# A change to a kernel

A Trainium2 kernel in raw Bass. Each change is traced through the code before it is run; then its result is given, and at the end why.

## The inputs

The reference program's inputs, by name, type and shape:

~~~text
x: float32 [8, 512, 256]
ctx_1024: float32 [8, 512, 256]
mask_Bx1xS2_bf1: bool [8, 1, 512]
L0_xattn_Wk: float32 [256, 256]
L0_xattn_bk: float32 [256]
L0_xattn_Wv: float32 [256, 256]
L0_xattn_bv: float32 [256]
L0_xattn_Wq: float32 [256, 256]
L0_xattn_bq: float32 [256]
L0_xattn_Wo: float32 [256, 256]
L0_xattn_bo: float32 [256]
L0_ffn_ln1_g: float32 [256]
L0_ffn_ln1_b: float32 [256]
L0_ffn_ln2_g: float32 [256]
L0_ffn_ln2_b: float32 [256]
L0_ffn_w_qkv: float32 [256, 768]
L0_ffn_w_o: float32 [256, 256]
L0_ffn_w_gate: float32 [256, 8]
L0_ffn_w1: float32 [8, 256, 1024]
L0_ffn_b1: float32 [8, 1024]
L0_ffn_w2: float32 [8, 1024, 256]
L0_ffn_b2: float32 [8, 256]
L1_xattn_Wq: float32 [256, 256]
L1_xattn_bq: float32 [256]
L1_xattn_Wk: float32 [256, 256]
L1_xattn_bk: float32 [256]
L1_xattn_Wv: float32 [256, 256]
L1_xattn_bv: float32 [256]
L1_ffn_w_gate: int32 [768, 256]
L1_ffn_w_up: int32 [768, 256]
L1_ffn_w_down: int32 [256, 768]
~~~

## The kernel

This version passes the check below. Parts that the changes do not touch are left out, as marked.

~~~python
import numpy as np
import concourse.bass as bass
from concourse import mybir
from contextlib import ExitStack
F32 = mybir.dt.float32
BF16 = mybir.dt.bfloat16
I32 = mybir.dt.int32
U8 = mybir.dt.uint8
U32 = mybir.dt.uint32
F16 = mybir.dt.float16
ALU = mybir.AluOpType
ACT = mybir.ActivationFunctionType
AX = mybir.AxisListType
ds = bass.ds
P = 128
B, S, D = 8, 512, 256
TT = S // P
DC = D // P
H, HD = 16, 16
HP = 32
GH = 4
NG = H // GH
G_ALL = B * NG
EPS = 1e-5
NEG = -1e30
E_N, FF = 8, 1024
FC = FF // P
NT = B * TT
TE = 256
CHOSEN = 2
TILES = CHOSEN * B * S // TE + E_N - 1
# ... lines 32 to 35 left out
NPART = 3
NTERM = 6
KM = NTERM * HD
K_MAX = KM + 1
K_EXP = KM + 1 + NPART
class Chain:
    def __init__(self, eng, sem):
        self.eng, self.sem, self.n = eng, sem, 0
# ... lines 44 to 47 left out
    def reset(self):
        self.eng.sem_clear(self.sem)
        self.n = 0
# ... lines 51 to 59 left out
def inverse_deviations(pool, c, mv, rstd, var_ready, rstd_ready, times):
    power, var, eps, own = c.half_power
    pool.memset(power[:], -0.5).then_inc(own, 1)
    pool.memset(eps[:], EPS).then_inc(own, 1)
    pool.wait_ge(own, 2)
    with pool.Fori(0, times) as k:
        pool.wait_ge(var_ready, k + 1)
        pool.tensor_tensor(var[:], mv[:, :, 1], eps[:], ALU.add).then_inc(own, 1)
        pool.wait_ge(own, k + 3)
# ... lines 69 to 72 left out
    def sb(self, name, shape, dt=F32):
        return self.stack.enter_context(self.nc.sbuf_tensor(f"{self.tag}_{name}", shape, dt))
    def ps(self, name, shape, dt=F32):
        return self.stack.enter_context(self.nc.psum_tensor(f"{self.tag}_{name}", shape, dt))
    def sem(self, name):
        self.sems.append(self.stack.enter_context(self.nc.semaphore(f"{self.tag}_{name}")))
        return self.sems[-1]
def phase_tokens(nc, c, stage, w, scr):
# ... lines 81 to 104 left out
    if stage == 2:
# ... lines 106 to 117 left out
        xfs = [c.sb(f"xfs{p}", [P, TT, 2, D], F16) for p in range(2)]
# ... lines 119 to 126 left out
    set_done = c.sem("set_done")
# ... lines 128 to 169 left out
    with nc.Block() as block:
        @block.sync
        def _(sp):
            for tile, src in consts:
                sp.dma_start(tile[:], src).then_inc(const_in, 16)
            def load(n, par):
                sp.wait_ge(x_used, n + 1)
                sp.dma_start(xin[par][:], scr["x_src"][ds(n, 1)].rearrange("o (t p) d -> p (o t) d", p=P)
                             ).then_inc(x_in[par], 16)
                if stage == 2:
                    sp.dma_start(y0[par][:], scr["y_src"][ds(n, 1)].rearrange("o (t p) d -> p (o t) d", p=P)
                                 ).then_inc(x_in[par], 16)
                sp.wait_ge(c_used, n + 1)
                if stage == 0:
                    src = scr["c_src"][ds(n, 1)].rearrange("o (c p) s -> p (o c) s", p=P)
                else:
                    src = scr["c_src"][ds(n * NG, NG)].rearrange("g p s -> p g s")
                sp.dma_start(cin[par][:], src).then_inc(c_in[par], 16)
# ... lines 188 to 191 left out
            def store(n, par):
# ... lines 193 to 198 left out
                if stage == 2:
                    sp.wait_ge(xfs_ready, n + 1)
                    sp.dma_start(scr["xfs"][ds(n, 1)].rearrange("o (t p) c -> p (o t) c", p=P),
                                 xfs[par][:].rearrange("p t r d -> p t (r d)")).then_inc(v_out[par], 16)
# ... lines 203 to 380 left out
        def _(act):
# ... lines 382 to 386 left out
            def project(n, par, k, scale, bias):
# ... lines 388 to 399 left out
                for u in range(DC):
                    act.copy(parts[par][:, k, 0, u, :], full[:, k, u, :]).then_inc(full_ready, 1)
            def transposed(n, par):
                act.wait_ge(tr_ps, n + 1)
                act.wait_ge(yT_used, n)
                if stage != 1:
                    act.copy(yT[:].rearrange("p c s -> p (c s)"), psT[:]).then_inc(yT_ready, 1)
# ... lines 407 to 410 left out
            def body(n, par):
# ... lines 412 to 419 left out
                    else:
                        act.wait_ge(y_ready, n + 1)
                        act.wait_ge(v_out[par], (n - par) * 8)
                        act.copy(xfs[par][:, :, 0, :], y[par][:]).then_inc(hi_ready, 1)
# ... lines 424 to 428 left out
                        act.copy(gT[:], psQ[0][0:E_N, :]).then_inc(gT_ready, 1)
# ... lines 430 to 515 left out
def phase_attention(nc, c, causal, scr):
    SLOTS = 8
    LA = 2
    U = GH * TT
    NP_BUF = 8
    K6 = [c.sb(f"K6_{s}", [K_EXP, GH, S], BF16) for s in range(SLOTS)]
    Q6 = [c.sb(f"Q6_{s}", [K_EXP, GH, S], BF16) for s in range(SLOTS)]
    V = [c.sb(f"V_{s}", [P, TT, GH * HP]) for s in range(SLOTS)]
# ... lines 524 to 541 left out
    psS = [psS_all[:, k] for k in range(NS)]
    rowc = c.sb("rowc", [1 + NPART, GH, S], BF16)
    psE = [c.ps(f"psE{k}", [P, S]) for k in range(NE)]
# ... lines 545 to 551 stand in the diff
    nparts_ready, nT_ps, nrow_ready = c.sem("nparts_ready"), c.sem("nT_ps"), c.sem("nrow_ready")
    nrow_in = [c.sem(f"nrow_in{s}") for s in range(2)]
    oT_ready, den_ps, on_ready, rc_ready = c.sem("oT_ready"), c.sem("den_ps"), c.sem("on_ready"), c.sem("rc_ready")
    one_set = c.sem("one_set")
    spread_ps, rcx_ready = c.sem("spread_ps"), c.sem("rcx_ready")
# ... lines 557 to 562 stand in the diff
        with eng.Fori(0, 3) as i:
            for s in range(1, SLOTS + 1):
                step(i * SLOTS + s, s % SLOTS)
        for G in range(3 * SLOTS + 1, G_ALL):
            step(G, G % SLOTS)
    def last_of(G, k):
        return isinstance(G, int) and G + k >= G_ALL
    n_set = 10 if causal else 6
    with nc.Block() as block:
        @block.gpsimd
        def _(pool):
# ... lines 574 to 578 left out
                               pattern=[[-1, P]], channel_multiplier=1).then_inc(set_done, 1)
            pool.affine_select(out=identb[:], in_=identb[:], compare_op=ALU.not_equal, fill=1.0, base=0,
                               pattern=[[-1, P]], channel_multiplier=1).then_inc(set_done, 1)
# ... lines 582 to 587 stand in the diff
                pool.affine_select(out=cmq[:], in_=cmq[:], compare_op=ALU.is_ge, fill=NEG, base=0,
                                   pattern=[[-1, P]], channel_multiplier=1).then_inc(set_done, 1)
                pool.affine_select(out=cmk[:], in_=cmk[:], compare_op=ALU.is_ge, fill=NEG, base=0,
# ... lines 591 to 593 left out
            with pool.Fori(0, G_ALL // 2) as i:
# ... lines 595 to 600 left out
        def _(sp):
            def load(G, s):
                if not (isinstance(G, int) and G < SLOTS):
                    sp.wait_ge(oT_ready, G - SLOTS + 1)
                g = s % NG
                blk, half = g // 2, g % 2
                row = (G - g) // 2 + blk if isinstance(G, int) else half_of(G - g) + blk
                at = 0
                for r in range(NPART):
                    m = NPART - r
                    src = scr["qk"][ds(row, 1), 0, 0:m].rearrange("o t (d e h) n -> (o t d) e (h n)", d=HD, e=2)
                    sp.dma_start(K6[s][at:at + m * HD].rearrange("p h n -> p (h n)"), src[:, half, :]
                                 ).then_inc(g_in[s], 16)
                    src = scr["qk"][ds(row, 1), 1, r].rearrange("o (d e h) n -> (o d) e (h n)", d=HD, e=2)
                    sp.dma_start(Q6[s][at:at + m * HD].rearrange("p h n -> p (h n)"),
                                 src[:, half, :].unsqueeze(0).to_broadcast([m, HD, GH * S])
                                 ).then_inc(g_in[s], 16)
                    at += m * HD
                b = (G - g) // NG if isinstance(G, int) else quarter_of(G - g)
                sp.dma_start(V[s][:], scr["v"][ds(b, 1), :, g * GH * HP:(g + 1) * GH * HP]
                             .rearrange("o (t p) c -> p (o t) c", p=P)).then_inc(g_in[s], 16)
                if not causal:
# ... lines 623 to 636 stand in the diff
                for r in range(NPART):
                    sp.dma_start(Q6[s][KM + 1 + r:KM + 2 + r, :, :],
                                 nrow[s % 2][r * GH:(r + 1) * GH, :]).then_inc(nrow_in[s % 2], 16)
            def result(G, s):
                sp.wait_ge(on_ready, 2 + G + 1)
# ... lines 642 to 650 stand in the diff
                if not last_of(G, SLOTS - 1):
                    load(G + SLOTS - 1, (s - 1) % SLOTS)
            steps(sp, 0, step)
# ... lines 654 to 663 stand in the diff
                h, t = j // TT, j % TT
                bank = psS[j % NS]
                n = (t + 1) * P if causal else S
                pe.wait_ge(s_free, G * U + j + 1)
                last = pe.matmul(bank[:, 0:n], Q6[s][0:K_MAX, h, t * P:(t + 1) * P], K6[s][0:K_MAX, h, 0:n],
                                 start=True, stop=not causal)
                if causal:
                    last = pe.matmul(bank[:, t * P:n], identb[:], cmq[:], start=False, stop=True)
                last.then_inc(s_ps, 1)
            def shifted(G, s, j):
                t, h = j // GH, j % GH
                bank = psE[j % NE]
                q0 = t * P if causal else 0
                if not (isinstance(G, int) and G == 0 and j < NE):
                    pe.wait_ge(p_ready, G * U + j + 1 - NE)
                last = pe.matmul(bank[:, 0:S - q0], K6[s][0:K_EXP, h, t * P:(t + 1) * P], Q6[s][0:K_EXP, h, q0:S],
                                 start=True, stop=not causal)
                if causal:
                    last = pe.matmul(bank[:, 0:P], identb[:], cmk[:], start=False, stop=True)
                last.then_inc(e_ps, 1)
            def weigh(G, s, j):
                t, h = j // GH, j % GH
                q0 = t * P if causal else 0
# ... lines 687 to 707 left out
            def spread(G, s):
# ... lines 709 to 713 left out
                                     rcx[s % 2][:, t * P:(t + 1) * P], ident[:],
                                     start=True, stop=True)
# ... lines 716 to 724 stand in the diff
                    first = True
                else:
                    first = False
                pe.wait_ge(nrow_in[s % 2], (G - s % 2) * 24 + 48)
                more = not last_of(G, LA)
# ... lines 730 to 735 stand in the diff
                    shifted(G, s, j)
                    if j >= 3:
                        weigh(G, s, j - 3)
                    elif j < 2 and not first:
                        weigh(G - 1, (s - 1) % SLOTS, U - 3 + 2 * j)
                        if j == 0:
                            weigh(G - 1, (s - 1) % SLOTS, U - 2)
                    if j == 4 and not first:
# ... lines 744 to 750 stand in the diff
            steps(pe, 0, step)
            G, s = G_ALL - 1, (G_ALL - 1) % SLOTS
# ... lines 753 to 757 left out
        def _(act):
            def evacuate(G, s):
                act.wait_ge(pv_done, G * U + U)
                act.wait_ge(on_ready, G + 1)
                act.copy(oT[s % 2][:], psO[:]).then_inc(oT_ready, 1)
            def step(G, s):
                for j in range(U):
                    t = j // GH
                    n = S - t * P if causal else S
                    act.wait_ge(e_ps, G * U + j + 1)
                    if not (isinstance(G, int) and G == 0 and j < NP_BUF):
                        act.wait_ge(pv_done, G * U + j + 1 - NP_BUF)
# ... lines 770 to 775 stand in the diff
        def _(dve):
            link = Chain(dve, dve_own)
            last = dve.memset(rowc[:], 1.0)
            if causal:
                link(last)
                last = dve.memset(rowc[0:1], 0.0)
            last.then_inc(rows_set, 1)
            def top(G, s, j):
                h, t = j // TT, j % TT
                n = (t + 1) * P if causal else S
                if not causal and j % 2 == 0:
                    return
                dve.wait_ge(s_ps, G * U + j + 1)
                if causal:
# ... lines 790 to 794 left out
            def shift_part(G, s, k):
                m = nm[s % NM_BUF]
                np_ = nparts[:].rearrange("p t (r h) -> p r t h", r=NPART)
                if k == 0:
                    dve.wait_ge(s_free, G * U + U + NS)
                    dve.wait_ge(nT_ps, G)
                    dve.tensor_copy(np_[:, 0], m[:]).then_inc(part_done, 1)
                    return
                dve.wait_ge(part_done, G * NPART + k)
                if k == 1:
                    dve.tensor_tensor(nr[:], m[:], np_[:, 0], ALU.subtract).then_inc(part_done, 1)
                elif k == 2:
                    dve.tensor_copy(np_[:, 1], nr[:]).then_inc(part_done, 1)
                else:
                    dve.tensor_tensor(np_[:, 2], nr[:], np_[:, 1], ALU.subtract).then_inc(nparts_ready, 1)
# ... lines 810 to 820 left out
                    dve.wait_ge(o_out[s % 2], (G - s % 2) * 8)
                dve.tensor_tensor(on[s % 2][:], oT[s % 2][:], psM[:], ALU.mult).then_inc(on_ready, 1)
# ... lines 823 to 831 stand in the diff
                for j in range(U):
                    if j in PART_AT and not last_of(G, 1):
                        shift_part(G + 1, (s + 1) % SLOTS, PART_AT.index(j))
                    if not last_of(G, LA):
                        top(G + LA, (s + LA) % SLOTS, j)
                    if j == 5 and not first:
# ... lines 838 to 844 stand in the diff
            invert(G_ALL - 1, (G_ALL - 1) % SLOTS)
            scale(G_ALL - 1, (G_ALL - 1) % SLOTS)
def phase_experts(nc, c, scr):
    w1h = c.sb("w1h", [P, E_N, 2, DC, FF], F16)
# ... lines 849 to 856 stand in the diff
    scan = [c.sb(f"scan{k}", [P, NT, E_N]) for k in range(2)]
    pos = c.sb("pos", [P, NT, E_N])
    tri, ones = c.sb("tri", [P, P], BF16), c.sb("ones", [P, P], BF16)
    NM = B * S // TE
    grid_i, grid = c.sb("grid_i", [P, NM], I32), c.sb("grid", [P, NM])
    tile_i, tile_f = c.sb("tile_i", [P, TILES], I32), c.sb("tile_f", [P, TILES])
    cmp = c.sb("cmp", [P, E_N, NM])
    cmp2 = c.sb("cmp2", [P, TILES, E_N])
# ... lines 865 to 868 left out
    emap_f, emap = c.sb("emap_f", [P, TILES]), c.sb("emap", [P, TILES], I32)
    slot_f, slot = c.sb("slot_f", [P, CHOSEN, NT]), c.sb("slot", [P, CHOSEN, NT], U32)
    gsel = c.sb("gsel", [P, CHOSEN, NT])
    identh = c.sb("identh", [P, P], F16)
    xt = [c.sb(f"xt{p}", [P, 2, 2 * D], F16) for p in range(2)]
    xT = [c.sb(f"xT{p}", [P, 2 * DC, TE], F16) for p in range(2)]
    b1 = [c.sb(f"b1_{p}", [P, FC]) for p in range(2)]
# ... lines 876 to 892 stand in the diff
        with eng.Fori(1, TILES // 2) as i:
            for q in range(2):
                body(i * 2 + q, q)
        if TILES % 2:
            body(TILES - 1, 0)
    with nc.Block() as block:
        @block.sync
# ... lines 900 to 905 stand in the diff
                        sp.wait_ge(w_ready, 2 * e + k - 1)
                    src = scr["w1"][e].rearrange("(c p) f -> p c f", p=P) if k == 0 else (
                        scr["w2"][e].rearrange("(c p) d -> p c d", p=P))
                    sp.dma_start(stage[k][:].rearrange("p (c f) -> p c f", c=DC if k == 0 else FC), src
                                 ).then_inc(w_in[k], 16)
            sp.wait_ge(slot_ready, 2)
            sp.dma_start(scr["slots"], slot[:]).then_inc(slot_out, 16)
            sp.dma_start(scr["gsel"], gsel[:]).then_inc(slot_out, 16)
            sp.wait_ge(xs_out, 16 * CHOSEN * NT)
            def load(s, q):
                e = sp.value_load(emap[0:1, ds(s, 1)], min_val=0, max_val=E_N - 1)
                if not (isinstance(s, int) and s < 2):
                    sp.wait_ge(x_ps, s - 1)
                    sp.wait_ge(h_free, (s - 1) * FC + 8)
                sp.dma_start(b1[q][:], scr["b1"][ds(e, 1)].rearrange("o p f -> p (o f)")).then_inc(xt_in[q], 16)
                sp.dma_start(xt[q][:], scr["xs"][ds(s * TE, TE)].rearrange("(h p) c -> p h c", p=P)
                             ).then_inc(xt_in[q], 16)
            def store(s, q):
                sp.wait_ge(y_free, s + 2)
                sp.dma_start(scr["ys"][ds(s * TE, TE)].rearrange("(h p) d -> p h d", p=P), yo[q][:]
                             ).then_inc(y_out[q], 16)
            def body(s, q):
                load(s, q)
# ... lines 929 to 931 left out
            store(TILES - 2, TILES % 2)
            store(TILES - 1, 1 - TILES % 2)
            sp.wait_ge(slot_out, 32)
            for q in range(2):
# ... lines 936 to 948 stand in the diff
            pool.iota(grid_i[:], pattern=[[TE, NM]], base=0, channel_multiplier=0).then_inc(set_done, 1)
            pool.iota(tile_i[:], pattern=[[1, TILES]], base=0, channel_multiplier=0).then_inc(set_done, 1)
            pool.wait_ge(set_done, 5)
            pool.affine_select(out=tri[:], in_=tri[:], compare_op=ALU.is_gt, fill=0.0, base=0,
                               pattern=[[1, P]], channel_multiplier=-1).then_inc(set_done, 1)
            pool.affine_select(out=identh[:], in_=identh[:], compare_op=ALU.not_equal, fill=1.0, base=0,
# ... lines 955 to 976 stand in the diff
            dve.wait_ge(gr_in, 16)
            dve.wait_ge(set_done, 9)
            rank, gate = gr[:, :, 1, :], gr[:, :, 0, :]
            dve.tensor_scalar(seld[:].rearrange("p (n e) -> p n e", e=E_N), rank, CHOSEN - 0.5, None, ALU.is_lt
                              ).then_inc(sel_ready, 1)
            dve.tensor_scalar(first[:], rank, 0.5, None, ALU.is_lt)
            link(dve.tensor_scalar(second[:], rank, 1.0, None, ALU.is_equal))
            dve.wait_ge(cum_ps, 1)
            a = 0
            link(dve.tensor_copy(scan[0][:].rearrange("p n e -> p (n e)"), psY[1][:, 0:NT * E_N]))
            step = 1
            while step < NT:
                dve.tensor_copy(scan[1 - a][:, 0:step, :], scan[a][:, 0:step, :])
                link(dve.tensor_tensor(scan[1 - a][:, step:, :], scan[a][:, step:, :], scan[a][:, 0:NT - step, :], ALU.add))
                a, step = 1 - a, step * 2
            link(dve.tensor_copy(count[:], scan[a][:, NT - 1, :]))
            link(dve.tensor_tensor(pos[:].rearrange("p n e -> p (n e)"), scan[a][:].rearrange("p n e -> p (n e)"),
                                   psY[1][:, 0:NT * E_N], ALU.subtract))
            link(dve.tensor_tensor(pos[:].rearrange("p n e -> p (n e)"), pos[:].rearrange("p n e -> p (n e)"),
                                   psY[0][:, 0:NT * E_N], ALU.add))
# ... lines 997 to 1006 left out
            link(dve.tensor_scalar(start[:], start[:], float(TE), None, ALU.mult))
            link(dve.tensor_tensor(pos[:], pos[:], start[:].unsqueeze(1).to_broadcast([P, NT, E_N]), ALU.add))
            for k, chosen in enumerate((first, second)):
# ... lines 1010 to 1013 left out
            dve.tensor_copy(slot[:], slot_f[:]).then_inc(slot_ready, 1)
            link(dve.tensor_tensor(cmp2[:], tile_f[:].unsqueeze(2).to_broadcast([P, TILES, E_N]),
                                   ends[z][:].unsqueeze(1).to_broadcast([P, TILES, E_N]), ALU.is_ge))
            link(dve.tensor_reduce(emap_f[:], cmp2[:], axis=AX.X, op=ALU.add))
            dve.tensor_scalar(emap[:], emap_f[:], float(E_N - 1), None, ALU.min).then_inc(slot_ready, 1)
            for e in range(E_N):
                for k, wh in enumerate((w1h, w2h)):
                    dve.wait_ge(hi_done, 2 * e + k + 1)
                    src = stage[k][:]
                    flat = wh[:, e].rearrange("p r c f -> p r (c f)")
                    dve.scalar_tensor_tensor(out=flat[:, 1, :], in0=src, scalar=WSCALE, in1=flat[:, 0, :],
                                             op0=ALU.mult, op1=ALU.subtract).then_inc(w_ready, 1)
            link.reset()
            def out_tile(s, q):
                dve.wait_ge(y_ps, s + 1)
                if not (isinstance(s, int) and s < 2):
                    dve.wait_ge(y_out[q], (s - q) * 8)
                dve.tensor_scalar(yo[q][:, 0, :], psY[0][:, 0:D], 1.0 / WSCALE, None, ALU.mult)
                dve.tensor_scalar(yo[q][:, 1, :], psY[1][:, 0:D], 1.0 / WSCALE, None, ALU.mult)
                dve.drain().then_inc(y_free, 1)
            dve.sem_inc(y_free, 1)
            def body(s, q):
                if not (isinstance(s, int) and s < 2):
                    dve.wait_ge(y_ps, s - 1)
                for f in range(FP):
                    two = slice(2 * f, 2 * f + 2)
                    dve.wait_ge(h_free, s * FC + 2 * f + 2 + 8)
                    link(dve.tensor_copy(hl[q][:, 0, two, :], hf[:, two, :]))
                    dve.tensor_tensor(hl[q][:, 1, two, :], hf[:, two, :], hl[q][:, 0, two, :], ALU.subtract
                                      ).then_inc(hl_ready, 1)
                    if f == 1 and not (isinstance(s, int) and s == 0):
                        out_tile(s - 1, 1 - q)
                link.reset()
            tiles(dve, body)
            out_tile(TILES - 1, 1 - TILES % 2)
        @block.scalar
        def _(act):
            for e in range(E_N):
# ... lines 1052 to 1057 stand in the diff
                if not (isinstance(s, int) and s < 2):
                    act.wait_ge(h_ps, (s - 1) * FP)
                act.copy(xT[q][:].rearrange("p c t -> p (c t)"), psX[q][:]).then_inc(x_ready, 1)
            transposed(0, 0)
            def body(s, q):
                for f in range(FC):
                    act.wait_ge(h_ps, s * FP + f // 2 + 1)
                    if not (isinstance(s, int) and s == 0) and f % 2 == 0:
                        act.wait_ge(hl_ready, (s - 1) * FP + f // 2 + 1)
                    act.activation(hf[:, f, :], psH[f // 2][:, f % 2, :], ACT.Gelu_apprx_tanh, bias=b1[q][:, f:f + 1],
                                   scale=1.0 / WSCALE).then_inc(h_free, 1)
                    if f == 3 and not (isinstance(s, int) and s == TILES - 1):
# ... lines 1070 to 1072 left out
        def _(pe):
            pe.wait_ge(set_done, 9)
            pe.wait_ge(sel_ready, 1)
            pe.matmul(psY[0][:, 0:NT * E_N], tri[:], seld[:], start=True, stop=True)
            pe.matmul(psY[1][:, 0:NT * E_N], ones[:], seld[:], start=True, stop=True).then_inc(cum_ps, 1)
            def transpose(s, q):
                pe.wait_ge(xt_in[q], (s - q) * 16 + 32)
                if not (isinstance(s, int) and s < 2):
                    pe.wait_ge(x_ready, s - 1)
                for ch in range(2 * DC):
                    for h in range(2):
                        last = pe.transpose(psX[q][:, ch * TE + h * P:ch * TE + (h + 1) * P],
                                            xt[q][:, h, ch * P:(ch + 1) * P], identh[:])
                last.then_inc(x_ps, 1)
            def hidden(s, q, e, f):
                pe.wait_ge(h_free, s * FC + 2 * f + 2)
                for j in range(2):
                    fc = 2 * f + j
                    n = 0
                    for wp, xp in PRODUCTS:
                        for d in range(DC):
                            last = pe.matmul(psH[f][:, j, :],
                                             w1h[:, ds(e, 1), wp, d, fc * P:(fc + 1) * P].rearrange("p o f -> p (o f)"),
                                             xT[q][:, xp * DC + d, :], start=n == 0, stop=n == len(PRODUCTS) * DC - 1)
                            n += 1
                last.then_inc(h_ps, 1)
            def output(s, q, e, f):
                pe.wait_ge(hl_ready, s * FP + f + 1)
                if f == 0:
                    pe.wait_ge(y_free, s + 1)
                for t in range(2):
                    for fc in (2 * f, 2 * f + 1):
                        for n, (wp, hp) in enumerate(PRODUCTS):
                            last = pe.matmul(psY[t][:, 0:D], hl[q][:, hp, fc, t * P:(t + 1) * P],
                                             w2h[:, ds(e, 1), wp, fc, :].rearrange("p o d -> p (o d)"),
                                             start=fc == 0 and n == 0, stop=fc == FC - 1 and n == len(PRODUCTS) - 1)
                if f == FP - 1:
                    last.then_inc(y_ps, 1)
            pe.wait_ge(slot_ready, 2)
            pe.wait_ge(w_ready, 2 * E_N)
            transpose(0, 0)
            def expert_of(s):
                return pe.value_load(emap[0:1, ds(s, 1)], min_val=0, max_val=E_N - 1)
            def body(s, q):
                pe.wait_ge(x_ready, s + 1)
# ... lines 1118 to 1120 left out
                for f in range(FP):
# ... lines 1122 to 1127 left out
                    if f == 1 and not (isinstance(s, int) and s == TILES - 1):
                        transpose(s + 1, 1 - q)
            tiles(pe, body)
            e = expert_of(TILES - 1)
            for f in (2, 3):
                output(TILES - 1, 1 - TILES % 2, e, f)
def phase_last(nc, c, w, scr):
# ... lines 1135 to 1141 left out
    wf = c.sb("wf", [P, DC * F2])
    wgate, wup = (c.sb(n, [P, 2, DC, F2], F16) for n in ("wgate", "wup"))
    wdown = c.sb("wdown", [P, 2, F2C, D], F16)
# ... lines 1145 to 1157 left out
    qT = c.sb("qT", [P, 2, DC, S], F16)
    vf = c.sb("vf", [P, TT, D])
    vv = [c.sb(f"vv{p}", [P, 2, TT, D], F16) for p in range(2)]
    pr = c.sb("pr", [P, TT, S])
    pp = c.sb("pp", [P, 2, TT, S], F16)
    pT = c.sb("pT", [P, 2, TT, S], F16)
    sg = c.sb("sg", [P, 2, S])
    hf = c.sb("hf", [P, 2, S])
    hT = c.sb("hT", [P, 2, F2C, S], F16)
# ... lines 1167 to 1169 left out
    psT = c.ps("psT", [P, 4 * S], F16)
# ... lines 1171 to 1176 left out
    t_free, exp_done, ph_ready, kqh_ready, ctxh_ready, vh_ready, yah_ready, yfh_ready, silu_done, hh_ready, wh_ready = (
        c.sem(n) for n in ("t_free", "exp_done", "ph_ready", "kqh_ready", "ctxh_ready", "vh_ready", "yah_ready",
                           "yfh_ready", "silu_done", "hh_ready", "wh_ready"))
    max_ready, pl_ready, kq_ready, ctx_ready, v_ready, ya_ready, yf_ready, hl_ready, w_ready = (
        c.sem(n) for n in ("max_ready", "pl_ready", "kq_ready", "ctx_ready", "v_ready", "ya_ready", "yf_ready",
                           "hl_ready", "w_ready"))
    wf_ready, vf_ready, yaf_ready, yff_ready, h_ready, b_free, x_used, yg_used, xo_ready = (
        c.sem(n) for n in ("wf_ready", "vf_ready", "yaf_ready", "yff_ready", "h_ready", "b_free", "x_used",
                           "yg_used", "xo_ready"))
    set_done, bias_ready, var_ready, rstd_ready, dve_own, pool_own = (
        c.sem(n) for n in ("set_done", "bias_ready", "var_ready", "rstd_ready", "dve_own", "pool_own"))
    n_const = 5
    def is_(n, *values):
        return isinstance(n, int) and n in values
# ... lines 1191 to 1222 left out
    with nc.Block() as block:
        @block.sync
        def _(sp):
            for dst, src in ((bq[:], w["bq"]), (bk[:], w["bk"]), (bv[:], w["bv"]), (slots[:], scr["slots"]),
                             (gsel[:], scr["gsel"])):
                sp.dma_start(dst, src).then_inc(const_in, 16)
            for k, name in enumerate(("wq", "wk", "wv")):
                sp.dma_start(pr[:, k, :].rearrange("p (c d) -> p c d", c=DC), w[name]).then_inc(const_in, 16)
            def load_c(n, par):
                if not is_(n, 0, 1):
                    sp.wait_ge(ctx_ready, n - 1)
                sp.dma_start(cin[par][:], scr["ctxT"][ds(n, 1)].rearrange("o (c p) s -> p (o c) s", p=P)
                             ).then_inc(c_in[par], 16)
            def load_x(n, par):
                if not is_(n, 0, 1):
                    sp.wait_ge(x_used, n - 1)
                sp.dma_start(xin[par][:], scr["x2"][ds(n, 1)].rearrange("o (t p) d -> p (o t) d", p=P)
                             ).then_inc(x_in[par], 16)
            load_c(0, 0)
            load_x(0, 0)
            load_c(1, 1)
            for k, name in enumerate(("gate", "up", "down")):
                if k > 0:
                    sp.wait_ge(wf_ready, k)
                sp.dma_start(wi[:].rearrange("p (c f) -> p c f", c=DC if k < 2 else F2C),
                             w[name]).then_inc(wi_in, 16)
            load_x(1, 1)
            def body(n, par):
                if not is_(n, B - 2, B - 1, B):
                    load_c(n + 2, par)
                    load_x(n + 2, par)
                if not is_(n, 0):
                    sp.wait_ge(xo_ready, n)
                    sp.dma_start(scr["out"][ds(n - 1, 1)].rearrange("o (t p) d -> p (o t) d", p=P), xo[1 - par][:]
# ... lines 1257 to 1261 left out
        def _(pool):
# ... lines 1263 to 1270 left out
            def gather(n):
                if n >= 2:
                    pool.wait_ge(yg_used, n - 1)
                for t in range(TT):
                    for k in range(CHOSEN):
                        at = n * TT + t
                        pool.indirect_dma_start(yg[n % 2][:, t, k, :], None, scr["y"],
# ... lines 1278 to 1293 left out
        def _(dve):
# ... lines 1295 to 1316 left out
            def combine(n, par, k):
                if k == 0:
                    dve.wait_ge(x_in[par], (n - par) * 8 + 16)
                    dve.wait_ge(yg_in[par], (n - par) * (8 * CHOSEN * TT) + 16 * CHOSEN * TT)
                for t in range(TT):
                    g = gsel[:, k:k + 1, ds(n * TT + t, 1)].rearrange("p k t -> p (k t)")
# ... lines 1323 to 1325 left out
                if k == CHOSEN - 1:
# ... lines 1327 to 1365 left out
            def hidden(m, f):
                dve.wait_ge(u_ps, u_up(m) + f + 1)
                dve.wait_ge(silu_done, m * F2C + f + 1)
                if f >= 2:
                    dve.wait_ge(hl_ready, m * F2C + f - 1)
                dve.scalar_tensor_tensor(out=hf[:, f % 2, :], in0=psU[f % 2][:], scalar=SCALE2 / IS / YS * HS,
                                         in1=sg[:, f % 2, :], op0=ALU.mult, op1=ALU.mult).then_inc(h_ready, 1)
            def hidden_low(m, f):
                dve.wait_ge(hh_ready, m * F2C + f + 1)
                dve.tensor_tensor(hT[:, 1, f, :], hf[:, f % 2, :], hT[:, 0, f, :], ALU.subtract
                                  ).then_inc(hl_ready, 1)
# ... lines 1377 to 1402 left out
            for k, wt in enumerate((wq, wk, wv)):
                dve.wait_ge(wh_ready, k + 1)
                low(wt[:, 1].rearrange("p c d -> p (c d)"), pr[:, k, :], WS, wt[:, 0].rearrange("p c d -> p (c d)")
                    ).then_inc(w_ready, 1)
# ... lines 1407 to 1412 left out
            context_low(1, 1)
            keys_low(0, 0)
# ... lines 1415 to 1431 stand in the diff
                    maximum(n, 0)
                    maximum(n, 1)
# ... lines 1434 to 1450 left out
                for f in range(F2C):
                    if ffn:
                        hidden(n - 1, f)
                        if f > 0:
# ... lines 1455 to 1460 stand in the diff
                    attended(n, par)
                    if not is_(n, B - 2, B - 1):
# ... lines 1463 to 1473 left out
                link.reset()
            bodies(dve, body)
        @block.scalar
        def _(act):
            act.wait_ge(const_in, 16 * (n_const + 3))
            def flat(tile):
                return tile.rearrange("p a b -> p (a b)")
            def context_high(n, par):
# ... lines 1482 to 1484 left out
                act.copy(flat(ctx[par][:, 0]), flat(cin[par][:])).then_inc(ctxh_ready, 1)
# ... lines 1486 to 1497 left out
            def values_high(n, par):
                act.wait_ge(vf_ready, n + 1)
                act.copy(flat(vv[par][:, 0]), flat(vf[:])).then_inc(vh_ready, 1)
            def transposed(unit):
                act.wait_ge(t_ps, unit + 1)
                act.copy(yT[:].rearrange("p r c s -> p (r c s)"), psT[:]).then_inc(t_free, 1)
# ... lines 1504 to 1516 left out
            def prob_high(n, t):
# ... lines 1518 to 1520 left out
                act.copy(pp[:, 0, t, :], pr[:, t, :]).then_inc(ph_ready, 1)
            def prob_transposed(n, t):
# ... lines 1523 to 1525 left out
                act.copy(pT[:, :, :, t * P:(t + 1) * P].rearrange("p r k q -> p (r k) q"),
# ... lines 1527 to 1536 left out
            def hidden_high(m, f):
# ... lines 1538 to 1540 left out
                act.copy(hT[:, 0, f, :], hf[:, f % 2, :]).then_inc(hh_ready, 1)
            def att_norm_high(n):
# ... lines 1543 to 1545 left out
                act.mul(flat(yap[:, 0]), flat(ya[:]), YS).then_inc(yah_ready, 1)
            def ffn_norm_high(n):
# ... lines 1548 to 1550 left out
                act.mul(flat(yfp[:, 0]), flat(yf[:]), YS).then_inc(yfh_ready, 1)
            for k, wt in enumerate((wq, wk, wv)):
                act.mul(flat(wt[:, 0]), pr[:, k, :], WS).then_inc(wh_ready, 1)
            act.wait_ge(bias_ready, 1)
            context_high(0, 0)
            att_norm_high(0)
            context_high(1, 1)
            keys_high(0, 0)
# ... lines 1559 to 1567 stand in the diff
                if att:
                    exponential(n, 0)
# ... lines 1570 to 1583 left out
                    values_high(n + 1, 1 - par)
                for f in range(F2C):
                    if ffn:
# ... lines 1587 to 1592 stand in the diff
                        prob_transposed(n, 2 * f - 2)
                        prob_transposed(n, 2 * f - 1)
                if ffn:
# ... lines 1596 to 1606 left out
        def _(pe):
            pe.wait_ge(set_done, 2)
            pe.wait_ge(w_ready, 3)
            def wide(bank, wt, u, src):
                i = 0
                for wp, xp in PRODUCTS:
                    for d in range(DC):
                        last = pe.matmul(bank[:], wt[:, wp, d, u * P:(u + 1) * P], src[:, xp, d, :],
# ... lines 1615 to 1678 left out
            def gate_up(m, f):
                if f == 0:
                    pe.wait_ge(t_free, t_ffn(m) + 1)
                    if is_(m, 0):
                        pe.wait_ge(w_ready, 5)
# ... lines 1684 to 1689 left out
                wide(psG[f % 2], wgate, f, yT).then_inc(g_ps, 1)
# ... lines 1691 to 1694 left out
                wide(psU[f % 2], wup, f, yT).then_inc(u_ps, 1)
            def down(m, tiles):
                if 0 in tiles:
                    pe.wait_ge(hl_ready, m * F2C + F2C)
                    if is_(m, 0):
                        pe.wait_ge(w_ready, 6)
                for t in tiles:
                    pe.wait_ge(b_free, b_down(m) + t - 1)
                    tall(psB[t % 2], hT, wdown, F2C, t).then_inc(b_ps, 1)
# ... lines 1704 to 1752 left out
def build(nc, a, out):
    def scratch(name, shape, dt=F32):
        return nc.dram_tensor(f"s_{name}", shape, dt).ap()
    qk0, qk1 = (scratch(f"qk{k}", [B * DC, 2, NPART, P, S], BF16) for k in range(2))
    v0, v1 = (scratch(f"v{k}", [B, S, H * HP]) for k in range(2))
    o0, o1 = (scratch(f"o{k}", [G_ALL, P, S]) for k in range(2))
    mask = scratch("mask", [B, S], BF16)
    x1, y1, base = (scratch(n, [B, S, D]) for n in ("x1", "y1", "base"))
    xfs = scratch("xfs", [B, S, 2 * D], F16)
    gates = scratch("gates", [B, P, TT, 2, E_N])
    xs = scratch("xs", [TILES * TE, 2 * D], F16)
    ys = scratch("ys", [TILES * TE, D])
    slots = scratch("slots", [P, CHOSEN, NT], U32)
    gsel = scratch("gsel", [P, CHOSEN, NT])
    def chunks(ap):
        return ap.rearrange("(c p) n -> p c n", p=P)
    def phase(tag, run, *args):
        with ExitStack() as stack:
            c = Ctx(nc, tag, stack)
            run(nc, c, *args)
            for sem in c.sems:
                nc.sync.sem_clear(sem)
            nc.all_engine_barrier()
    phase("mask", phase_mask, a["mask"], mask)
    phase("t0", phase_tokens, 0,
          {"wk": chunks(a["wk0"]), "wq": chunks(a["wq0"]), "wv": chunks(a["wv0"]), "bk": a["bk0"], "bq": a["bq0"],
           "bv": a["bv0"].partition_broadcast(P)},
          {"x_src": a["x"], "c_src": a["ctxT"], "qk": qk0, "v": v0})
    phase("a0", phase_attention, False, {"qk": qk0, "v": v0, "mask": mask, "o": o0})
    phase("t1", phase_tokens, 1,
# ... lines 1783 to 1789 stand in the diff
          {"x_src": x1, "y_src": y1, "c_src": o1, "x_dst": base, "xfs": xfs, "gates": gates})
    phase("ex", phase_experts, {"w1": a["w1"], "w2": a["w2"], "b1": a["b1"], "xfs": xfs, "gates": gates, "xs": xs,
                                "ys": ys, "slots": slots, "gsel": gsel})
    phase("la", phase_last,
# ... lines 1794 to 1797 left out
def kernel(**inputs):
# ... lines 1799 to 1804 left out
    def padded(wt):
        out = np.zeros((H, HP, D), wt.dtype)
        out[:, :HD] = wt.reshape(H, HD, D)
# ... lines 1808 to 1827 left out
    for name, v in arrays.items():
        feed[f"in_{name}"] = np.ascontiguousarray(v)
        args[name] = nc.dram_tensor(f"in_{name}", v.shape, mybir.dt.from_np(v.dtype), kind="ExternalInput").ap()
# ... lines 1831 to 1833 left out
~~~

## The check

Each version is built for the chip and then run in the instruction-level simulator with its race detector on. The run must end, and the outputs must be finite and agree with the reference within bounds. A version can fail by a data race, a semaphore race, a deadlock, NaN or inf, wrong values, a read of memory that it has not written, or a refusal by the build. The simulator fills memory that was never written with NaN and refuses most reads of bytes that still belong to an earlier tile.

## Change 1, to the kernel above

~~~diff
--- before.py
+++ after.py
@@ -545,7 +545,7 @@
     psO = c.ps("psO", [P, S])
     psM = c.ps("psM", [P, S])
     psMb = psM[:, :].bitcast(BF16)
-    set_done, rows_set, rows_in = c.sem("set_done"), c.sem("rows_set"), c.sem("rows_in")
+    set_done, rows_set, rows_in = c.sem("set_done"), c.sem("rows_set"), [c.sem(f"rows_in{s}") for s in range(SLOTS)]
     g_in = [c.sem(f"g_in{s}") for s in range(SLOTS)]
     s_ps, s_free = c.sem("s_ps"), c.sem("s_free")
     e_ps, p_ready, pv_done = c.sem("e_ps"), c.sem("p_ready"), c.sem("pv_done")
@@ -557,6 +557,11 @@
     o_out = [c.sem(f"o_out{s}") for s in range(2)]
     dve_own, part_done = c.sem("dve_own"), c.sem("part_done")
     PART_AT = (0, 2, 4, 6)
+    ZROWS = TILES * TE // G_ALL
+    ZR = 3
+    if causal:
+        zero = c.sb("zero", [ZROWS // ZR, ZR * 2 * D], F16)
+        zero_set, zero_out = c.sem("zero_set"), c.sem("zero_out")
     N_LOAD = 2 * NPART + (1 if causal else 2)
     def steps(eng, first, step):
         step(0, 0)
@@ -582,6 +587,7 @@
             pool.affine_select(out=pick[:], in_=pick[:], compare_op=ALU.not_equal, fill=1.0, base=-HD,
                                pattern=[[-HP, GH]], channel_multiplier=1).then_inc(set_done, 1)
             if causal:
+                pool.memset(zero[:], 0.0).then_inc(zero_set, 1)
                 pool.memset(cmq[:], 0.0).then_inc(set_done, 1)
                 pool.memset(cmk[:], 0.0).then_inc(set_done, 1)
                 pool.wait_ge(set_done, 8)
@@ -623,14 +629,7 @@
                     sp.dma_start(K6[s][KM:KM + 1, :, :],
                                  scr["mask"][ds(b, 1), :].unsqueeze(1).to_broadcast([1, GH, S])
                                  ).then_inc(g_in[s], 16)
-            for G in range(LA):
-                load(G, G)
-            sp.wait_ge(rows_set, 1)
-            for s in range(SLOTS):
-                k0 = 0 if causal else 1
-                sp.dma_start(K6[s][KM + k0:K_EXP, :, :], rowc[k0:, :, :]).then_inc(rows_in, 16)
-                sp.dma_start(Q6[s][KM:KM + 1, :, :], rowc[1:2, :, :]).then_inc(rows_in, 16)
-            for G in range(LA, SLOTS):
+            for G in range(SLOTS):
                 load(G, G)
             def maxima(G, s):
                 sp.wait_ge(nrow_ready, G + 1)
@@ -642,9 +641,14 @@
                 sp.dma_start(scr["o"][ds(G, 1)].rearrange("o p s -> p (o s)"), on[s % 2][:]
                              ).then_inc(o_out[s % 2], 16)
             maxima(0, 0)
+            if causal:
+                sp.wait_ge(zero_set, 1)
             def step(G, s):
                 if not last_of(G, 1):
                     maxima(G + 1, (s + 1) % SLOTS)
+                if causal:
+                    sp.dma_start(scr["xs"][ds(G * ZROWS, ZROWS)].rearrange("(p r) c -> p (r c)", r=ZR), zero[:]
+                                 ).then_inc(zero_out, 16)
                 if isinstance(G, int) and G == 0:
                     return
                 result(G - 1, (s - 1) % SLOTS)
@@ -654,10 +658,11 @@
             result(G_ALL - 1, (G_ALL - 1) % SLOTS)
             for k in range(2):
                 sp.wait_ge(o_out[k], 16 * (G_ALL // 2))
+            if causal:
+                sp.wait_ge(zero_out, 16 * G_ALL)
         @block.tensor
         def _(pe):
             pe.wait_ge(set_done, n_set)
-            pe.wait_ge(rows_in, 16 * 2 * SLOTS)
             pe.sem_inc(s_free, NS)
             pe.sem_inc(on_ready, 2)
             def score(G, s, j):
@@ -716,9 +721,10 @@
                 last.then_inc(spread_ps, 1)
             for G in range(LA):
                 pe.wait_ge(g_in[G], 16 * N_LOAD)
+                pe.wait_ge(rows_in[G], 32)
                 for j in range(U):
                     score(G, G, j)
-                    if G == 1 and j == 10:
+                    if G == 1 and j == 5:
                         maxima(0, 0)
             def step(G, s):
                 if isinstance(G, int) and G == 0:
@@ -730,6 +736,7 @@
                 s2 = (s + LA) % SLOTS
                 if more:
                     pe.wait_ge(g_in[s2], loads_of(G + LA, s2))
+                    pe.wait_ge(rows_in[s2], 32)
                 for j in range(U):
                     if more:
                         score(G + LA, s2, j)
@@ -744,7 +751,7 @@
                         denominators(G - 1, (s - 1) % SLOTS)
                     if j == 8 and not last_of(G, 1):
                         maxima(G + 1, (s + 1) % SLOTS)
-                    if j == 13 and not first:
+                    if j == 12 and not first:
                         spread(G - 1, (s - 1) % SLOTS)
             def loads_of(G, s):
                 return (G - s) * (16 * N_LOAD // SLOTS) + 16 * N_LOAD
@@ -770,6 +777,11 @@
                     act.activation(prob[j % NP_BUF][:, 0:n], psE[j % NE][:, 0:n], ACT.Exp).then_inc(p_ready, 1)
                     if j == 1 and not (isinstance(G, int) and G == 0):
                         evacuate(G - 1, (s - 1) % SLOTS)
+            act.wait_ge(rows_set, 1)
+            k0 = 0 if causal else 1
+            for s in range(SLOTS):
+                act.dma_start(K6[s][KM + k0:K_EXP, :, :], rowc[k0:, :, :]).then_inc(rows_in[s], 16)
+                act.dma_start(Q6[s][KM:KM + 1, :, :], rowc[1:2, :, :]).then_inc(rows_in[s], 16)
             steps(act, 0, step)
             evacuate(G_ALL - 1, (G_ALL - 1) % SLOTS)
         @block.vector
@@ -823,9 +835,9 @@
             for G in range(LA):
                 for j in range(U):
                     top(G, G, j)
-                    if G == 1 and j % 2 and j < 8:
-                        shift_part(0, 0, j // 2)
-                    if G == 1 and j == 11:
+                    if G == 1 and j < 4:
+                        shift_part(0, 0, j)
+                    if G == 1 and j == 7:
                         shift_rows(0, 0)
             def step(G, s):
                 first = isinstance(G, int) and G == 0
@@ -838,7 +850,7 @@
                         invert(G - 1, (s - 1) % SLOTS)
                     if j == 9 and not last_of(G, 1):
                         shift_rows(G + 1, (s + 1) % SLOTS)
-                    if j == 15 and not first:
+                    if j == 14 and not first:
                         scale(G - 1, (s - 1) % SLOTS)
             link.reset()
             steps(dve, 0, step)
@@ -849,8 +861,6 @@
     w2h = c.sb("w2h", [P, E_N, 2, FC, D], F16)
     stage = [c.sb(f"stage{p}", [P, DC * FF]) for p in range(2)]
     gr = c.sb("gr", [P, NT, 2, E_N])
-    xr = [c.sb(f"xr{p}", [P, TT, 2 * D], F16) for p in range(2)]
-    zero = xr[0]
     seld = c.sb("seld", [P, NT * E_N], BF16)
     first = c.sb("first", [P, NT, E_N])
     second = c.sb("second", [P, NT, E_N])
@@ -876,17 +886,22 @@
     hf = c.sb("hf", [P, FC, TE])
     hl = [c.sb(f"hl{p}", [P, 2, FC, TE], F16) for p in range(2)]
     yo = [c.sb(f"yo{p}", [P, 2, D]) for p in range(2)]
+    hb = hf[:].rearrange("p f t -> p (f t)").bitcast(F16)
+    ROW = TT * 2 * D
+    xr = [c.sb(f"xr{p}", [P, ROW], F16)[:] for p in range(2)] + [hb[:, k * ROW:(k + 1) * ROW] for k in range(2)] + [
+        hl[q][:, r].rearrange("p f t -> p (f t)") for q in range(2) for r in range(2)]
     psX = [c.ps(f"psX{p}", [P, 2 * DC * TE], F16) for p in range(2)]
     psH = [c.ps(f"psH{k}", [P, 2, TE]) for k in range(4)]
     psY = [c.ps(f"psY{k}", [P, 512]) for k in range(2)]
     FP = FC // 2
     PRODUCTS = ((0, 0), (0, 1), (1, 0))
-    (gr_in, set_done, sel_ready, cum_ps, slot_ready, slot_out, xs_zero, xs_out, hi_done, w_ready, own, own_act,
-     x_ps, x_ready, h_ps, h_free, hl_ready, y_ps, y_free, grid_set) = (
-        c.sem(n) for n in ("gr_in", "set_done", "sel_ready", "cum_ps", "slot_ready", "slot_out", "xs_zero", "xs_out",
+    (gr_in, set_done, sel_ready, cum_ps, slot_ready, slot_out, xs_out, hi_done, w_ready, own, own_act,
+     x_ps, x_ready, h_ps, h_free, hl_ready, y_ps, y_free) = (
+        c.sem(n) for n in ("gr_in", "set_done", "sel_ready", "cum_ps", "slot_ready", "slot_out", "xs_out",
                            "hi_done", "w_ready", "own", "own_act", "x_ps", "x_ready", "h_ps", "h_free", "hl_ready",
-                           "y_ps", "y_free", "grid_set"))
-    w_in, xr_in, xt_in, y_out = ([c.sem(f"{n}{p}") for p in range(2)] for n in ("w_in", "xr_in", "xt_in", "y_out"))
+                           "y_ps", "y_free"))
+    w_in, xt_in, y_out = ([c.sem(f"{n}{p}") for p in range(2)] for n in ("w_in", "xt_in", "y_out"))
+    xr_in = [c.sem(f"xr_in{b}") for b in range(B)]
     def tiles(eng, body):
         for s in range(2):
             body(s, s)
@@ -900,6 +915,9 @@
         def _(sp):
             sp.dma_start(gr[:].rearrange("p n r e -> p (n r e)").rearrange("p (b c) -> p b c", b=B),
                          scr["gates"].rearrange("b p t r e -> p b (t r e)")).then_inc(gr_in, 16)
+            for b in range(B):
+                sp.dma_start(xr[b].rearrange("p (t c) -> p t c", t=TT), scr["xfs"][b].rearrange("(t p) c -> p t c", p=P)
+                             ).then_inc(xr_in[b], 16)
             for e in range(E_N):
                 for k in range(2):
                     if e > 0:
@@ -936,13 +954,6 @@
                 sp.wait_ge(y_out[q], 16 * ((TILES + 1 - q) // 2))
         @block.gpsimd
         def _(pool):
-            pool.memset(zero[:], 0.0).then_inc(grid_set, 1)
-            pool.wait_ge(grid_set, 1)
-            rows = TT * P
-            for k in range(0, TILES * TE, rows):
-                n = min(rows, TILES * TE - k)
-                pool.dma_start(scr["xs"][k:k + n].rearrange("(t p) c -> p t c", p=P), zero[:, 0:n // P, :]
-                               ).then_inc(xs_zero, 16)
             pool.memset(tri[:], 1.0).then_inc(set_done, 1)
             pool.memset(ones[:], 1.0).then_inc(set_done, 1)
             pool.memset(identh[:], 0.0).then_inc(set_done, 1)
@@ -955,22 +966,14 @@
                                pattern=[[-1, P]], channel_multiplier=1).then_inc(set_done, 1)
             pool.tensor_copy(grid[:], grid_i[:]).then_inc(set_done, 1)
             pool.tensor_copy(tile_f[:], tile_i[:]).then_inc(set_done, 1)
-            pool.wait_ge(xs_zero, 16 * len(range(0, TILES * TE, rows)))
-            def rows_in(b):
-                if b >= 2:
-                    pool.wait_ge(xs_out, 16 * CHOSEN * TT * (b - 1))
-                pool.dma_start(xr[b % 2][:], scr["xfs"][b].rearrange("(t p) c -> p t c", p=P)).then_inc(xr_in[b % 2], 16)
-            rows_in(0)
             pool.wait_ge(slot_ready, 1)
             for b in range(B):
-                if b + 1 < B:
-                    rows_in(b + 1)
-                pool.wait_ge(xr_in[b % 2], 16 * (b // 2 + 1))
+                pool.wait_ge(xr_in[b], 16)
                 for t in range(TT):
                     for k in range(CHOSEN):
                         at = b * TT + t
                         pool.indirect_dma_start(scr["xs"], bass.IndirectOffsetOnAxis(slot[:, k, at:at + 1], 0),
-                                                xr[b % 2][:, t, :], None).then_inc(xs_out, 16)
+                                                xr[b][:, t * 2 * D:(t + 1) * 2 * D], None).then_inc(xs_out, 16)
         @block.vector
         def _(dve):
             link = Chain(dve, own)
@@ -1052,6 +1055,7 @@
                 for k, wh in enumerate((w1h, w2h)):
                     act.wait_ge(w_in[k], 16 * (e + 1))
                     act.mul(wh[:, e, 0].rearrange("p c f -> p (c f)"), stage[k][:], WSCALE).then_inc(hi_done, 1)
+            act.wait_ge(xs_out, 16 * CHOSEN * NT)
             act.sem_inc(h_free, 8)
             def transposed(s, q):
                 act.wait_ge(x_ps, s + 1)
@@ -1415,17 +1419,17 @@
             values(0)
             values_low(0, 0)
             queries_low(0)
-            for k, wt in enumerate((wgate, wup, wdown)):
+            dve.wait_ge(w_ready, 3)
+            link.reset()
+            def int_weights(k):
                 dve.wait_ge(wi_in, 16 * (k + 1))
                 if k > 0:
                     dve.wait_ge(w_ready, 3 + k)
                 link(dve.tensor_scalar(wf[:], wi[:], IS, None, ALU.mult))
                 dve.sem_inc(wf_ready, 1)
                 dve.wait_ge(wh_ready, 3 + k + 1)
-                flat = wt[:].rearrange("p r c f -> p r (c f)")
+                flat = (wgate, wup, wdown)[k][:].rearrange("p r c f -> p r (c f)")
                 dve.tensor_tensor(flat[:, 1], wf[:], flat[:, 0], ALU.subtract).then_inc(w_ready, 1)
-            dve.wait_ge(w_ready, 6)
-            link.reset()
             def body(n, par):
                 front, att, ffn = not is_(n, B - 1, B), not is_(n, B), not is_(n, 0)
                 if att:
@@ -1455,6 +1459,8 @@
                             hidden_low(n - 1, f - 1)
                     if front and f < len(pieces):
                         pieces[f]()
+                    if is_(n, 0) and f < 3:
+                        int_weights(f)
                 if ffn:
                     hidden_low(n - 1, F2C - 1)
                 if att:
@@ -1559,9 +1565,6 @@
             values_high(0, 0)
             att_transposed(0)
             queries_high(0)
-            for k, wt in enumerate((wgate, wup, wdown)):
-                act.wait_ge(wf_ready, k + 1)
-                act.copy(flat(wt[:, 0]), wf[:]).then_inc(wh_ready, 1)
             act.wait_ge(w_ready, 3)
             def body(n, par):
                 front, att, ffn = not is_(n, B - 1, B), not is_(n, B), not is_(n, 0)
@@ -1587,6 +1590,9 @@
                         silu(n - 1, f)
                         if f > 0:
                             hidden_high(n - 1, f - 1)
+                    if is_(n, 0) and f < 3:
+                        act.wait_ge(wf_ready, f + 1)
+                        act.copy(flat((wgate, wup, wdown)[f][:, 0]), wf[:]).then_inc(wh_ready, 1)
                     if f == 4 and front:
                         att_norm_high(n + 1)
                     if att and f in (1, 2):
@@ -1783,7 +1789,7 @@
           {"wk": chunks(a["wk1"]), "wq": chunks(a["wq1"]), "wv": chunks(a["wv1"]), "wo": chunks(a["wo0"]),
            "bo": a["bo0"], "lng": a["g1"], "lnb": a["be1"]},
           {"x_src": a["x"], "c_src": o0, "x_dst": x1, "y_dst": y1, "qk": qk1, "v": v1})
-    phase("a1", phase_attention, True, {"qk": qk1, "v": v1, "o": o1})
+    phase("a1", phase_attention, True, {"qk": qk1, "v": v1, "o": o1, "xs": xs})
     phase("t2", phase_tokens, 2,
           {"wo": chunks(a["wo1"]), "lngr": a["g2"].partition_broadcast(P), "lnbr": a["be2"].partition_broadcast(P),
            "wg": chunks(a["wg"]), "b2": a["b2"]},
~~~

### Trace

1. The hunks in order.
 - a: `rows_in` becomes 8 semaphores.
 - b: causal `zero` [104, 1536] F16, `zero_set`, `zero_out`.
 - c: GpSimd memset of `zero`.
 - d: row DMAs leave `sp`; `sp` writes `xs` zeros and waits `zero_out`.
 - e: PE waits `rows_in[s]`; `maxima(0, 0)` 10 to 5, `spread` 13 to 12.
 - f: ACT issues the row DMAs.
 - g: DVE `shift_part`/`shift_rows` earlier in the prelude; `scale` 15 to 14.
 - h: experts: `xr` becomes 8 views (2 own, 2 on `hf`, 4 on `hl`), `xr_in` 8 semaphores, zeroing removed, `sp` loads all, ACT waits `xs_out`.
 - i: last phase: int weight conversion moves from the prelude into `body`, n = 0, f < 3, on DVE and ACT.
 - j: `xs` passed to a1.

2. Zero shapes. TILES = 2·8·512/256 + 7 = 39, so `xs` has 9984 rows; G_ALL = 32, ZROWS = 312, 312/3 = 104 partitions of 3·512 = 1536 elements. The DRAM view `(p r) c -> p (r c)` is [104, 1536]. Trips G = 0, middle 16, last 31 write rows 0–311, 4992–5303, 9672–9983, so all rows are covered. The G = 0 DMA precedes `return`. The total is 32·16 = 512, which `sp.wait_ge(zero_out, 16 * G_ALL)` meets exactly. `sp.wait_ge(zero_set, 1)` orders the memset first. The phase barrier orders these writes before the experts' scatter. The buffer adds 3072 bytes; other sizes are left out, so no sum is formed.

3. Row DMAs. ACT waits `rows_set`, whose last memset follows the first through `link`. K rows are KM..KM+3 (causal) or KM+1..KM+3; Q row is KM. Loads write rows below KM, plus K row KM only when not causal; `nrow` writes Q rows KM+1 onward. These are disjoint. Two DMAs make 32 on `rows_in[s]`, and PE waits the full 32 for slots 0, 1 and then each `s2` before that slot's first score. The later trips find the value still at 32. Closed.

4. Attention prelude order: can PE at `G == 1 and j == 5` and DVE lock? DVE does part 3 after `top(1, 1, 3)`, needing s_ps = 20, which PE's score j = 3 gives before `maxima`. DVE's `shift_rows` at j = 7 follows `top(1, 1, 7)`, needing s_ps = 24; PE issues scores 6 and 7 after `maxima`, which needs only `nparts_ready` from DVE j = 3. Part 0 waits `s_free` 16 + NS, met by the tops of G = 0 and the initial NS. There is no cycle.

5. `spread` at 12, `scale` at 14. DVE's `shift_rows` at 9 needs score 9, before PE's 12. DVE's `top` 14 needs PE score 14, which comes after `spread`; then `scale` finds `spread_ps`. PE's `spread` waits are partly left out, but both `invert` (5) and `shift_rows` (9) on DVE precede 12. No cycle is visible.

6. Expert views. `hf` is 8·256·4 = 8192 bytes, 4096 F16 elements, two ROWs of 4·512 = 2048. `hl[q][:, r]` is 8·256 = 2048. Both fit. Question: can an activation overwrite a view before the scatter reads it? ACT's `act.wait_ge(xs_out, 16 * CHOSEN * NT)` waits 1024, all 64 scatters, before any `hf` write. DVE writes `hl` only after `h_free` 10 at s = 0, f = 0, which is 8 plus two activations after that wait. Ordered.
 The ACT wait needs `slot_ready` 1 from DVE and `xr_in` from `sp`, both before or independent of the weight loop. No cycle. Each `xr_in[b]` has one DMA and one wait of 16.

7. Removed expert code. `set_done` still reaches 5 before the affine selects (3 memsets, 2 iotas) and 9 after them. `xs_zero` and `grid_set` have no printed use left. The 64 indirect DMAs are no longer throttled: 64·128 = 8192 row writes. The Trainium skill warns that too many Pool-queue descriptors for the carveout can hang, without a count per ring here; this is left as a risk only.

8. Last phase, `sp`. Its order is `load_c(0)`, `load_x(0)`, `load_c(1)`, then for k = 0, 1, 2 `sp.wait_ge(wf_ready, k)` when k > 0 and the `wi` load, and only then `load_x(1, 1)`. So x of sequence 1 is requested only after `wf_ready` = 2.
 Formerly both increments came in DVE's prelude. Now `dve.sem_inc(wf_ready, 1)` number 2 comes in `int_weights(1)`, at the end of trip f = 1 of body n = 0.

9. What does DVE need before that point? In trips f = 0 and f = 1, `pieces[f]()` is issued ahead of `int_weights(f)`. `front` excludes B − 1 and B, so the front work of body n is for n + 1; ACT's `att_norm_high(n + 1)` at `f == 4 and front` confirms this. That norm needs x of n + 1, which comes from `combine(n + 1, ., 0)` and `combine(n + 1, ., 1)`.
 `combine(1, 1, 0)` waits `x_in[1]` at (1 − 1)·8 + 16 = 16, the increment of `load_x(1, 1)`.
 The list of `pieces` is left out. The two combine parts and the normalisation must come around or before f = 4, so combine belongs early, at f = 0 or 1 or before the loop.

10. The cycle, with combine at f ≤ 1: DVE stands at `dve.wait_ge(x_in[par], 16)`. `sp` stands at `sp.wait_ge(wf_ready, 2)` (or 1) and has not issued `load_x(1, 1)`. `wf_ready` 2 stands behind DVE's own wait in its queue, which is strict FIFO by the Trainium skill. No other printed line increments `wf_ready` or fills `x_in[1]`. Nothing moves. Only combine at f ≥ 2 would escape, which would crowd the norm against f = 4.

11. Rest of the weight move. ACT's copy for f waits `wf_ready` f + 1 and increments `wh_ready` to 4 + f; DVE's `int_weights` waits 3 + k + 1. These match. `wf` is rewritten only after `w_ready` 3 + k, the earlier subtraction, which itself waited for ACT's copy. PE's waits of `w_ready` 5 and 6 belong to m = 0, in body 1, later than the conversion. `dve.wait_ge(w_ready, 3)` precedes `link.reset()`. No fault besides the cycle.

12. Weighing. The attention and expert hunks close on their waits, the aliased `xr` views at ACT's `xs_out` wait. The serious finding is in the last phase: `load_x(1, 1)` now stands behind weight conversions that DVE issues inside body 0, after front work that wants that very load. The position of combine is in omitted lines, which leaves some doubt. The forecast is a deadlock between `sp` and DVE in the first body of the last phase.

Verdict before the run: it deadlocks (chance of passing: 33 in 100).

### Result

The version deadlocked.

~~~text
DeadlockException: Deadlock detected!
simulate(): machine quiescent with 32 timeline(s) still parked — deadlock:
  core 0 I-17612: parked on SemWait { wait: SyncWait { sync_type: semaphore, id: 190, ant_name: Some("la_wf_ready"), wait_mode: sem_ge_imm, wait_value: Some(1), wait_reg: None }, receive_overhead_ns: 0 }
  core 0 I-17768: parked on SemWait { wait: SyncWait { sync_type: semaphore, id: 141, ant_name: Some("la_var_ready"), wait_mode: sem_ge_imm, wait_value: Some(2), wait_reg: None }, receive_overhead_ns: 35 }
  core 0 I-18062: parked on SemWait { wait: SyncWait { sync_type: semaphore, id: 143, ant_name: Some("la_x_in1"), wait_mode: sem_ge_imm, wait_value: Some(16), wait_reg: None }, receive_overhead_ns: 11 }
  core 0 I-19240: parked on SemWait { wait: SyncWait { sync_type: semaphore, id: 190, ant_name: Some("la_wf_ready"), wait_mode: sem_ge_imm, wait_value: Some(1), wait_reg: None }, receive_overhead_ns: 8 }
[cut]
~~~

## Trying a fix

Step 10 of the trace found this cycle. In the cut message, `la_x_in1` 16 matches DVE's `combine(1, 1, 0)`; the two waits for `la_wf_ready` 1 match `sp` at k = 1 and ACT at f = 0. `load_x(1, 1)` must precede the weight loop.

~~~diff
--- before.py
+++ after.py
@@ -1246,4 +1246,5 @@
             load_x(0, 0)
             load_c(1, 1)
+            load_x(1, 1)
             for k, name in enumerate(("gate", "up", "down")):
                 if k > 0:
@@ -1251,5 +1252,4 @@
                 sp.dma_start(wi[:].rearrange("p (c f) -> p c f", c=DC if k < 2 else F2C),
                              w[name]).then_inc(wi_in, 16)
-            load_x(1, 1)
             def body(n, par):
                 if not is_(n, B - 2, B - 1, B):
~~~

`load_x(1, 1)` skips its wait for n = 1 and fills its own buffer, so `x_in[1]` reaches 16 without any `wf_ready`. DVE can then reach `int_weights(0)`, and `sp` and ACT follow. The DMA count stays the same and no space is added. The remaining risk is in left-out lines: a front piece at f < 3 may need ACT or `sp` work queued behind a weight wait. The printed order shows no such need, so passing is likely. Chance of passing: 86 in 100.

The patched version passed the check.

The run confirms that issuing `load_x(1, 1)` ahead of the weight loop cures the deadlock and that no left-out line hides another; no chip ran it. All of change 1 stays. Given up is the old queue order, in which the three `wi` loads went before that x load. The sentence that `load_x(1, 1)` must precede the weight loop is too strict: it needs only to stand before the first wait in that loop, `sp.wait_ge(wf_ready, k)` at k = 1. The hunks passed together, so none is proven alone. Pairing the `la_wf_ready` waits with queues was a likely reading.

## Why change 1 failed

The deciding rule is in the code: a queue runs its waits in order, so a producer placed behind a wait cannot supply what that wait needs. Before the change DVE made all three `wf_ready` increments in its prelude, and that protected the same `sp` order. That no wait for x of sequence 1 stood ahead of the first two is inferred from that version's pass, since some of these lines are left out. A chip would hang too (not run): the Trainium skill's VectorE queue is strict FIFO, and its page on debugging hangs lists an unsatisfiable set of semaphore waits as a cause.

The trace in hindsight. The forecast was right. Step 10 decided it.

Two steps hold a false claim. Step 5 says that DVE's `top` 14 needs PE score 14; in the non-causal phase `if not causal and j % 2 == 0:` returns there without a wait. `top` 13 then needs score 13, which PE also issues after `spread` at 12, so the conclusion of step 5 stands. Step 10 says "No other printed line increments `wf_ready` or fills `x_in[1]`". In fact `load_x(n + 2, par)` in body also fills `x_in[1]` when par is 1. It stands later on the same sync queue, so the cycle remains.

Step 9 placed combine from left-out lines. The parked value 1 on `wf_ready` settles that doubt: DVE stopped before `int_weights(0)`, so the x wait comes at f = 0 or before the loop.

Step 7's descriptor risk was left open. The patched version keeps those 64 unthrottled indirect DMAs, and its pass settles the matter only for the simulator.

To carry over. When a producer's increments move from a prelude into a loop body, list every load queued behind a wait for those increments, and check that the loop does not need one of these loads before it makes the increment.
